# FFN weight folding stage: loads split into a ring of eight pieces, loops unrolled, biases loaded once

A Trainium2 kernel in raw Bass, reviewed for correctness before it was run.

## The reference

~~~python
import numpy as np
import jax
import jax.numpy as jnp
def _softmax(x, axis=-1):
    return jax.nn.softmax(x, axis=axis)
def _gelu(x):
    return jax.nn.gelu(x, approximate=True)
def _silu(x):
    return jax.nn.silu(x)
def _sigmoid(x):
    return jax.nn.sigmoid(x)
def _layernorm(x, axis=-1, eps=1e-05):
    m = jnp.mean(x, axis=axis, keepdims=True)
    v = jnp.var(x, axis=axis, keepdims=True)
    return (x - m) / jnp.sqrt(v + eps)
def _scatter_add(tgt, idx, src, axis=0):
    return tgt.at[idx].add(src)
def _segment_sum(src, seg, n):
    return jax.ops.segment_sum(src, seg, n)
kernel_name = 'mk_hybrid_d1_jaxref_r4_beceff'
def setup_inputs(seed: int=0):
    np.random.seed(seed)
    _w = jnp.asarray
    def _L0_attn_a_setup():
        import jax, jax.numpy as jnp
        import numpy as np
        import math
        _OFFSETS = list(range(41)) + [128, 96, 384]
        key = jax.random.key(seed)
        B, T, C, H = (1, 512, 256, 16)
        HD = C // H
        J = len(_OFFSETS)
        k0, k1, k2, k3 = jax.random.split(key, 4)
        x = jax.random.normal(k0, (B, T, C), jnp.float32)
        w_qkv = jax.random.normal(k1, (C, 3 * C), jnp.float32) / math.sqrt(C)
        w_out = jax.random.normal(k2, (C, C), jnp.float32) / math.sqrt(C)
        delta_vals = jnp.log1p(jnp.asarray(_OFFSETS, jnp.float32))
        alphas = jnp.concatenate([jnp.linspace(0.2, 2.0, H - 1) * 1.5, jnp.array([1.0], jnp.float32)])
        pos_bias = -delta_vals[:, None] * alphas[None, :]
        scale_embed = 0.05 * jax.random.normal(k3, (J, HD), jnp.float32)
        if_gain = jnp.ones((H,), jnp.float32)
        return {'x': x, 'w_qkv': w_qkv, 'w_out': w_out, 'pos_bias': pos_bias, 'scale_embed': scale_embed, 'if_gain': if_gain}
    _L0_attn_a_in = _L0_attn_a_setup()
    def _L0_attn_b_setup():
        import jax, jax.numpy as jnp
        import numpy as np
        B, L, D = (2, 512, 256)
        H = 16
        DH = D // H
        def rope_tables(seq_len, dim):
            inv_freq = 1.0 / 10000.0 ** (jnp.arange(0, dim, 2, dtype=jnp.float32) / dim)
            t = jnp.arange(seq_len, dtype=jnp.float32)
            freqs = jnp.outer(t, inv_freq)
            emb = jnp.concatenate([freqs, freqs], -1)
            return (jnp.cos(emb), jnp.sin(emb))
        def rotate_half(x):
            x1, x2 = (x[..., :x.shape[-1] // 2], x[..., x.shape[-1] // 2:])
            return jnp.concatenate([-x2, x1], axis=-1)
        key = jax.random.key(seed)
        k1, k2, k3 = jax.random.split(key, 3)
        x = jax.random.normal(k1, (B, L, D), dtype=jnp.float32)
        Wqkv = jax.random.normal(k2, (D, 3 * D), dtype=jnp.float32) / np.sqrt(D)
        Wo = jax.random.normal(k3, (D, D), dtype=jnp.float32) / np.sqrt(D)
        return {'x': x, 'Wqkv': Wqkv, 'Wo': Wo}
    _L0_attn_b_in = _L0_attn_b_setup()
    def _L0_ffn_setup():
        import jax, jax.numpy as jnp
        import numpy as np
        NUM_GEMMS = 8
        HIDDEN = 256
        INTER = 1024
        key = jax.random.key(seed)
        k_x, k_w1, k_b1, k_w2, k_b2 = jax.random.split(key, 5)
        x = jax.random.normal(k_x, (8, 512, HIDDEN), dtype=jnp.float32)
        s1 = 1.0 / np.sqrt(HIDDEN)
        s2 = 1.0 / np.sqrt(INTER)
        W1 = jax.random.uniform(k_w1, (NUM_GEMMS, INTER, HIDDEN), jnp.float32, -s1, s1)
        b1 = jax.random.uniform(k_b1, (NUM_GEMMS, INTER), jnp.float32, -s1, s1)
        W2 = jax.random.uniform(k_w2, (NUM_GEMMS, HIDDEN, INTER), jnp.float32, -s2, s2)
        b2 = jax.random.uniform(k_b2, (NUM_GEMMS, HIDDEN), jnp.float32, -s2, s2)
        return {'x': x, 'W1': W1, 'b1': b1, 'W2': W2, 'b2': b2}
    _L0_ffn_in = _L0_ffn_setup()
    _d = {'L0_attn_a_x': _L0_attn_a_in['x'], 'L0_attn_a_w_qkv': _L0_attn_a_in['w_qkv'], 'L0_attn_a_w_out': _L0_attn_a_in['w_out'], 'L0_attn_a_pos_bias': _L0_attn_a_in['pos_bias'], 'L0_attn_a_scale_embed': _L0_attn_a_in['scale_embed'], 'L0_attn_a_if_gain': _L0_attn_a_in['if_gain'], 'L0_attn_b_Wqkv': _L0_attn_b_in['Wqkv'], 'L0_attn_b_Wo': _L0_attn_b_in['Wo'], 'L0_ffn_W1': _L0_ffn_in['W1'], 'L0_ffn_b1': _L0_ffn_in['b1'], 'L0_ffn_W2': _L0_ffn_in['W2'], 'L0_ffn_b2': _L0_ffn_in['b2']}
    _x0 = _d['L0_attn_a_x']
    _d['L0_attn_a_x'] = jax.random.normal(jax.random.fold_in(jax.random.key(seed), 1), (2, 2048, 256), dtype=_x0.dtype)
    del _x0
    return _d
def reference(L0_attn_a_x, L0_attn_a_w_qkv, L0_attn_a_w_out, L0_attn_a_pos_bias, L0_attn_a_scale_embed, L0_attn_a_if_gain, L0_attn_b_Wqkv, L0_attn_b_Wo, L0_ffn_W1, L0_ffn_b1, L0_ffn_W2, L0_ffn_b2):
    def _L0_attn_a_ref(x, w_qkv, w_out, pos_bias, scale_embed, if_gain):
        import jax, jax.numpy as jnp
        import numpy as np
        import math
        _OFFSETS = list(range(41)) + [128, 96, 384]
        B, T, C = x.shape
        H = if_gain.shape[0]
        HD = C // H
        deltas = jnp.asarray(_OFFSETS)
        qkv = x @ w_qkv
        q, k, v = jnp.split(qkv, 3, axis=-1)
        q = q.reshape(B, T, H, HD).transpose(0, 2, 1, 3)
        k = k.reshape(B, T, H, HD).transpose(0, 2, 1, 3)
        v = v.reshape(B, T, H, HD).transpose(0, 2, 1, 3)
        idx = jnp.arange(T)[:, None] - deltas[None, :]
        valid = idx >= 0
        idxc = jnp.maximum(idx, 0)
        k_g = k[:, :, idxc]
        v_g = v[:, :, idxc]
        k_mod = k_g * (1.0 + scale_embed)
        scale = 1.0 / math.sqrt(HD)
        scores = jnp.einsum('bhtd,bhtjd->bhtj', q, k_mod) * scale
        scores = scores + pos_bias.T[None, :, None, :]
        scores = jnp.where(valid[None, None], scores, jnp.finfo(scores.dtype).min)
        attn = jax.nn.softmax(scores, axis=-1)
        out = jnp.einsum('bhtj,bhtjd->bhtd', attn, v_g)
        out = out * if_gain[None, :, None, None]
        out = out.transpose(0, 2, 1, 3).reshape(B, T, C)
        return out @ w_out
    def _L0_attn_b_ref(x, Wqkv, Wo):
        import jax, jax.numpy as jnp
        import numpy as np
        B, L, D = (2, 512, 256)
        H = 16
        DH = D // H
        def rope_tables(seq_len, dim):
            inv_freq = 1.0 / 10000.0 ** (jnp.arange(0, dim, 2, dtype=jnp.float32) / dim)
            t = jnp.arange(seq_len, dtype=jnp.float32)
            freqs = jnp.outer(t, inv_freq)
            emb = jnp.concatenate([freqs, freqs], -1)
            return (jnp.cos(emb), jnp.sin(emb))
        def rotate_half(x):
            x1, x2 = (x[..., :x.shape[-1] // 2], x[..., x.shape[-1] // 2:])
            return jnp.concatenate([-x2, x1], axis=-1)
        b, l, d = x.shape
        qkv = (x @ Wqkv).reshape(b, l, 3, H, DH)
        q, k, v = (qkv[:, :, 0], qkv[:, :, 1], qkv[:, :, 2])
        cos, sin = rope_tables(l, DH)
        cos = cos[:, None, :]
        sin = sin[:, None, :]
        q = q * cos + rotate_half(q) * sin
        k = k * cos + rotate_half(k) * sin
        scale = DH ** (-0.5)
        scores = jnp.einsum('bqhd,bkhd->bhqk', q, k) * scale
        attn = jax.nn.softmax(scores, axis=-1)
        out = jnp.einsum('bhqk,bkhd->bqhd', attn, v)
        out = out.reshape(b, l, d)
        return out @ Wo
    def _L0_ffn_ref(x, W1, b1, W2, b2):
        import jax, jax.numpy as jnp
        import numpy as np
        NUM_GEMMS = 8
        HIDDEN = 256
        INTER = 1024
        orig_shape = x.shape
        token_num = int(np.prod(orig_shape[:-1]))
        m = token_num // NUM_GEMMS
        xg = x.reshape(NUM_GEMMS, m, HIDDEN)
        h1 = jnp.einsum('gmh,goh->gmo', xg, W1) + b1[:, None, :]
        h2 = jnp.einsum('gmo,gho->gmh', h1, W2) + b2[:, None, :]
        return h2.reshape(orig_shape)
    x = L0_attn_a_x
    x = x + _L0_attn_a_ref(_layernorm(x, axis=-1), L0_attn_a_w_qkv, L0_attn_a_w_out, L0_attn_a_pos_bias, L0_attn_a_scale_embed, L0_attn_a_if_gain)
    x = x + _L0_ffn_ref(_layernorm(x, axis=-1), L0_ffn_W1, L0_ffn_b1, L0_ffn_W2, L0_ffn_b2)
    x = x + _L0_attn_b_ref(_layernorm(x, axis=-1), L0_attn_b_Wqkv, L0_attn_b_Wo)
    x = x + _L0_ffn_ref(_layernorm(x, axis=-1), L0_ffn_W1, L0_ffn_b1, L0_ffn_W2, L0_ffn_b2)
    return x
_drawn_inputs = setup_inputs
def setup_inputs(seed=0):
    import zlib
    import numpy as np
    out = dict(_drawn_inputs(seed))
    spreads = {'L0_attn_a_if_gain': (1.0, 0.2)}
    factors = {'L0_attn_a_scale_embed': 3.544}
    for name, (base, spread) in spreads.items():
        noise = np.random.default_rng([zlib.crc32(name.encode()), seed]).standard_normal(out[name].shape)
        drawn = base * np.exp(spread * noise) if base else spread * noise
        out[name] = jnp.asarray(drawn.astype(out[name].dtype))
    for name, factor in factors.items():
        out[name] = (out[name] * factor).astype(out[name].dtype)
    return out
~~~

## The kernel before

This version passed the check below.

Parts that the change does not touch are left out, as marked.

~~~python
from contextlib import ExitStack
from itertools import accumulate
import numpy as np
import concourse.bass as bass
from concourse import mybir
F32 = mybir.dt.float32
BF16 = mybir.dt.bfloat16
ALU = mybir.AluOpType
ACT = mybir.ActivationFunctionType
AX_X = mybir.AxisListType.X
P = 128
BATCH, T, C = 2, 2048, 256
H, HD = 16, 16
KC = C // P
CH = 512
NCH = T // CH
TILES = CH // P
ORDER = list(range(40, -1, -1)) + [41, 42, 43]
OFFSETS = list(range(40, -1, -1)) + [128, 96, 384]
J = len(OFFSETS)
NEAR = 41
PAD = 384
GRP, HG = 4, H // 4
SLOT = 32
INTER = 1024
NG = 8
EPS = 1e-5
PARTS = 3
BANK_J = 16
BANKS = [min(BANK_J, J - BANK_J * k) for k in range((J + BANK_J - 1) // BANK_J)]
Q_STACK = [0, 0, 0, 1, 1, 2]
K_STACK = [0, 1, 2, 0, 1, 0]
KROWS = 6 * HD
PRODUCTS = [(c, bank, r, g) for c in range(KC) for bank in range(len(BANKS)) for r in range(4)
            for g in range(BANKS[bank] // 4)]
POOL_SHARE = 42
ON_POOL = [(k * POOL_SHARE) % len(PRODUCTS) < POOL_SHARE for k in range(len(PRODUCTS))]
N_DVE, N_POOL = ON_POOL.count(False), ON_POOL.count(True)
RING = 6
VRING = 12
SUMMED = []
for _unit in range(KC * len(BANKS)):
    _n = sum(1 for c, bank, _, _ in PRODUCTS if c * len(BANKS) + bank <= _unit)
    SUMMED.append((ON_POOL[:_n].count(False), ON_POOL[:_n].count(True)))
END = len(PRODUCTS)
QUADS = []
for _m, (_c, _bank, _r, _g) in enumerate(PRODUCTS):
    if _g == 0:
        QUADS.append([])
    QUADS[-1].append(_m)
RANK = [ON_POOL[:_m].count(ON_POOL[_m]) for _m in range(END)]
def fold_ffn(nc, W1, W2T, b1, b2, mt_d, bc_d):
    OC = INTER // P
    with ExitStack() as ctx:
        sb = lambda n, s, d: ctx.enter_context(nc.sbuf_tensor(n, s, d))
        sem = lambda n: ctx.enter_context(nc.semaphore(n))
        w1 = sb("w1", [P, 2, OC, C], F32)
        w2 = sb("w2", [P, 2, OC, C], F32)
        b1s = sb("b1s", [P, 2, OC], F32)
        b2s = sb("b2s", [1, 2, C], F32)
        mt = sb("mt", [P, 2, KC, C], F32)
        bc = sb("bc", [1, 2, C], F32)
        acc = sb("acc", [P, 2, C], F32)
        column = sb("column", [P, 1], F32)
        ps = ctx.enter_context(nc.psum_tensor("fold_ps", [P, 2, 4, CH], F32))
        loaded = [sem("fold_loaded0"), sem("fold_loaded1")]
        mm_done, evac, stored = sem("fold_mm"), sem("fold_evac"), sem("fold_stored")
        start, weighted, acc_step = sem("fold_start"), sem("fold_weighted"), sem("fold_acc_step")
        block = ctx.enter_context(nc.Block())
        @block.sync
        def _(sp):
            with sp.Fori(0, NG // 2) as i:
                for s in range(2):
                    g = i * 2 + s
                    sp.wait_ge(evac, i * 2 + s + 1)
                    sp.dma_start(w1[:, s], W1[g].rearrange("(k p) n -> p k n", p=P)).then_inc(loaded[s], 16)
                    sp.dma_start(w2[:, s], W2T[g].rearrange("(k p) n -> p k n", p=P)).then_inc(loaded[s], 16)
                    sp.dma_start(b1s[:, s], b1[g]).then_inc(loaded[s], 16)
                    sp.dma_start(b2s[:, s], b2[g].unsqueeze(0)).then_inc(loaded[s], 16)
        @block.tensor
        def _(pe):
            pe.wait_ge(start, 1)
            pe.sem_inc(mm_done, 2)
            with pe.Fori(0, NG // 2) as i:
                for s in range(2):
                    pe.wait_ge(loaded[s], i * 64 + 64)
                    pe.wait_ge(evac, i * 2 + s + 1)
                    for m in range(KC):
                        for k in range(OC):
                            pe.matmul(ps[:, s, m, 0:C], w1[:, s, k, m * P:(m + 1) * P], w2[:, s, k, :],
                                      start=(k == 0), stop=(k == OC - 1))
                    pe.wait_ge(weighted, i * 2 + s + 1)
                    pe.matmul(ps[0:1, s, 2, 0:C], column[:, :], acc[:, s, :], start=True, stop=True).then_inc(mm_done, 1)
        @block.vector
        def _(dve):
            dve.memset(column[:, :], 1.0).then_inc(start, 1)
            dve.sem_inc(evac, 2)
            dve.sem_inc(stored, 64)
            with dve.Fori(0, NG // 2) as i:
                for s in range(2):
                    dve.wait_ge(loaded[s], i * 64 + 64)
                    for k in range(OC):
                        if k == 0:
                            step = dve.tensor_scalar(acc[:, s, :], w2[:, s, k, :], b1s[:, s, k:k + 1], None, ALU.mult)
                        else:
                            step = dve.scalar_tensor_tensor(out=acc[:, s, :], in0=w2[:, s, k, :], scalar=b1s[:, s, k:k + 1],
                                                            in1=acc[:, s, :], op0=ALU.mult, op1=ALU.add)
                        if k < OC - 1:
                            step.then_inc(acc_step, 1)
                            dve.wait_ge(acc_step, (i * 2 + s) * (OC - 1) + (k + 1))
                    step.then_inc(weighted, 1)
                    dve.wait_ge(mm_done, i * 2 + s + 3)
                    dve.wait_ge(stored, i * 64 + 64)
                    dve.tensor_copy(mt[:, s], ps[:, s, 0:KC, 0:C])
                    dve.tensor_tensor(bc[:, s], ps[0:1, s, 2, 0:C], b2s[:, s], ALU.add).then_inc(evac, 1)
        @block.scalar
        def _(act):
            with act.Fori(0, NG // 2) as i:
                for s in range(2):
                    g = i * 2 + s
                    act.wait_ge(evac, i * 2 + s + 3)
                    act.dma_start(mt_d[g + 1].rearrange("(k p) n -> p k n", p=P), mt[:, s]).then_inc(stored, 16)
                    act.dma_start(bc_d[g + 1].unsqueeze(0), bc[:, s]).then_inc(stored, 16)
            act.dma_start(mt_d[0].rearrange("(k p) n -> p k n", p=P), mt[:, 1]).then_inc(stored, 16)
            act.dma_start(bc_d[0].unsqueeze(0), bc[:, 1]).then_inc(stored, 16)
            act.wait_ge(stored, 64 + 32 * NG + 32)
class LayerNorm:
    def __init__(self, sb, sem, PS, ones, spread, eps):
        self.PS, self.ones, self.spread, self.eps = PS, ones, spread, eps
        self.xm = sb("xm", [P, KC, CH], F32)
        self.sq = sb("sq", [P, KC, CH], F32)
        self.sd = sb("sd", [P, P], F32)
        self.rs = sb("rs", [P, P], F32)
        self.xn = sb("xn", [P, KC, CH], F32)
        (self.mean_ps, self.centered, self.squared, self.var_ps, self.sd_ready, self.rs_ready, self.rs_ps,
         self.xn_ready) = (sem(n) for n in ("mean_ps", "centered", "squared", "var_ps", "sd_ready", "rs_ready",
                                            "rs_ps", "xn_ready"))
    def wide(self, bank):
        return self.PS[:, bank, :].unsqueeze(1).broadcast_to([P, KC, CH])
    def mean(self, pe, banks, x):
        for k in range(KC):
            mm = pe.matmul(self.PS[:, banks[0], :], self.ones[:, :], x[:, k, :], start=(k == 0), stop=(k == KC - 1))
        mm.then_inc(self.mean_ps, 1)
    def center(self, dve, n, banks, x):
        dve.wait_ge(self.mean_ps, n)
        dve.tensor_tensor(self.xm[:, :, :], x[:, :, :], self.wide(banks[0]), ALU.subtract).then_inc(self.centered, 1)
    def square(self, act, n):
        act.wait_ge(self.centered, n)
        act.activation(self.sq[:, :, :], self.xm[:, :, :], ACT.Square).then_inc(self.squared, 1)
    def var(self, pe, n, banks):
        pe.wait_ge(self.squared, n)
        for k in range(KC):
            for q in range(TILES):
                mm = pe.matmul(self.PS[SLOT * q:SLOT * (q + 1), banks[1], 0:P], self.ones[:, 0:SLOT],
                               self.sq[:, k, q * P:(q + 1) * P], start=(k == 0), stop=(k == KC - 1))
        mm.then_inc(self.var_ps, 1)
    def root(self, act, n, banks):
        act.wait_ge(self.var_ps, n)
        act.activation(self.sd[:, :], self.PS[:, banks[1], 0:P], ACT.Sqrt, bias=self.eps[:, 0:1]).then_inc(self.sd_ready, 1)
    def inverse(self, dve, n):
        dve.wait_ge(self.sd_ready, n)
        dve.reciprocal(self.rs[:, :], self.sd[:, :]).then_inc(self.rs_ready, 1)
    def back(self, pe, n, banks):
        pe.wait_ge(self.rs_ready, n)
        for q in range(TILES):
            mm = pe.matmul(self.PS[:, banks[0], q * P:(q + 1) * P], self.spread[:, q, :], self.rs[:, :],
                           start=True, stop=True)
        mm.then_inc(self.rs_ps, 1)
    def normalise(self, dve, n, banks):
        dve.wait_ge(self.rs_ps, n)
        dve.tensor_tensor(self.xn[:, :, :], self.xm[:, :, :], self.wide(banks[0]), ALU.mult).then_inc(self.xn_ready, 1)
SLOTS = len(QUADS)
UNITS = 8
SKEW = P + NEAR - 1
# ... lines 175 to 177 left out
STEPS = [(4 * x + 4, "scores", x) for x in range(6)] + unit_steps() + [
# ... lines 179 to 181 left out
    (31, "load_tail", 0), (40, "load_angles", 0),
    (42, "y", 0), (43, "y", 1), (43, "add", 0), (44, "t_mean", 0), (45, "t_center", 0), (46, "t_var", 0), (47, "t_inverse", 0),
    (48, "t_back", 0), (49, "t_normalise", 0), (50, "ffn", 0), (51, "ffn", 1), (51, "update", 0), (51, "store_x", 0),
    (52, "t_mean", 1), (53, "t_center", 1), (54, "t_var", 1), (55, "t_inverse", 1), (56, "t_back", 1), (57, "t_normalise", 1),
# ... lines 186 to 188 left out
LAST_SLOT = NG * SLOTS + 44
def steps_in(slot):
    for at, step, arg in STEPS:
        j = (slot - at) // SLOTS
        if (slot - at) % SLOTS == 0 and 0 <= j < NG:
            yield j, step, arg
class Norm:
    def __init__(self, sb, sem, PS, bank, ones, spread, eps, name):
        self.PS, self.bank, self.ones, self.spread, self.eps = PS, bank, ones, spread, eps
        self.xm = sb(name + "xm", [P, KC, CH], F32)
        self.sd = sb(name + "sd", [P, P], F32)
        self.rs = sb(name + "rs", [P, P], F32)
        (self.mean_ps, self.centered, self.squared, self.var_ps, self.sd_ready, self.rs_ready, self.rs_ps,
         self.xn_ready) = (sem(name + n) for n in ("mean_ps", "centered", "squared", "var_ps", "sd_ready", "rs_ready",
                                                   "rs_ps", "xn_ready"))
    def wide(self):
        return self.PS[:, self.bank, :].unsqueeze(1).broadcast_to([P, KC, CH])
    def mean(self, pe, x):
        for k in range(KC):
            mm = pe.matmul(self.PS[:, self.bank, :], self.ones[:, :], x[:, k, :], start=(k == 0), stop=(k == KC - 1))
        mm.then_inc(self.mean_ps, 1)
    def center(self, dve, n, x):
        dve.wait_ge(self.mean_ps, n)
# ... lines 212 to 215 left out
    def var(self, pe, n, sq):
        pe.wait_ge(self.squared, n)
        for k in range(KC):
            for q in range(TILES):
                mm = pe.matmul(self.PS[SLOT * q:SLOT * (q + 1), self.bank, 0:P], self.ones[:, 0:SLOT],
                               sq[:, k, q * P:(q + 1) * P], start=(k == 0), stop=(k == KC - 1))
        mm.then_inc(self.var_ps, 1)
    def root(self, act, n):
        act.wait_ge(self.var_ps, n)
# ... lines 225 to 228 left out
    def back(self, pe, n):
        pe.wait_ge(self.rs_ready, n)
        for q in range(TILES):
            mm = pe.matmul(self.PS[:, self.bank, q * P:(q + 1) * P], self.spread[:, q, :], self.rs[:, :],
                           start=True, stop=True)
        mm.then_inc(self.rs_ps, 1)
    def normalise(self, dve, n):
        dve.wait_ge(self.rs_ps, n)
        dve.tensor_tensor(self.xm[:, :, :], self.xm[:, :, :], self.wide(), ALU.mult).then_inc(self.xn_ready, 1)
def head_slots(v):
    return v.rearrange("p (n s d) -> p n s d", s=4, d=HD)[:, :, 0:4:3, :]
def local_stage(nc, I, D):
    with ExitStack() as ctx:
        sb = lambda n, s, d: ctx.enter_context(nc.sbuf_tensor(n, s, d))
        sem = lambda n: ctx.enter_context(nc.semaphore(n))
        PS = ctx.enter_context(nc.psum_tensor("PSa", [P, 8, CH], F32))
        Q_BANK, SC_BANK, L_BANK, TURN_BANK, TAIL_BANK = (0, 1), 2, 3, (4, 5), (6, 7)
# ... lines 246 to 287 left out
        vb = sb("vb", [P, TILES, H, SLOT], F32)
        first_ld, const_ld, filled, made, cleared = (
            sem(n) for n in ("first_ld", "const_ld", "filled", "made", "cleared"))
        head_ld, k_ps, k_sb, q_ps, q_sb, v_ps, v_sb = (
            sem(n) for n in ("head_ld", "k_ps", "k_sb", "q_ps", "q_sb", "v_ps", "v_sb"))
        v96_ld = [sem("v96_ld0"), sem("v96_ld1")]
        skew_ld = [sem("skew_ld0"), sem("skew_ld1")]
        prod_d_ready, prod_d_used, prod_p_ready, prod_p_used, sc_sb = (
            sem(n) for n in ("prod_d_ready", "prod_d_used", "prod_p_ready", "prod_p_used", "sc_sb"))
        l_ps, masked, lg_shifted, exp_ready, attn_ready, dve_step = (
            sem(n) for n in ("l_ps", "masked", "lg_shifted", "exp_ready", "attn_ready", "dve_step"))
# ... lines 299 to 310 left out
        N_CONST = 7 + 8
# ... lines 312 to 318 left out
        def _(sp):
# ... lines 320 to 327 left out
            const(pbias[:, :, :], I["pos_bias"])
            sp.wait_ge(filled, 1)
            for h in range(8):
                const(se_t[HD * h:HD * (h + 1), :], I["se_t"])
            const(ident[:, :], I["ident"])
            const(vmask[:, :, :], I["vmask"])
            const(gain[:, :], I["gain"].partition_broadcast(P))
            sp.wait_ge(filled, 2)
            for b in range(2):
                sp.dma_start(D["skew"][b, 0:P * 8 * SKEW].rearrange("(t n) -> t n", t=P),
# ... lines 338 to 340 left out
            sp.wait_ge(cleared, 32)
            def step(j, what, i):
                w, cols = j * UNITS + i, slice((j + 1) * CH, (j + 2) * CH)
                if what == "load_head":
# ... lines 345 to 357 left out
                elif what == "skew":
# ... lines 359 to 365 left out
                    rows = skew[0:P * 8 * SKEW].rearrange("(t h s) -> t h s", t=P, h=8)
                    sp.dma_start(own[:, w % 2, :, :], rows[:, :, NEAR - 1:]).then_inc(skew_ld[w % 2], 16)
                    sp.dma_start(prev[0:NEAR - 1, w % 2, :, P - NEAR + 1:], rows[0:NEAR - 1, :, 0:NEAR - 1]).then_inc(skew_ld[w % 2], 16)
                elif what == "load_tail":
                    need(sp, x_stored, 16 * j)
                    need(sp, tn.centered, 2 * j)
                    sp.dma_start(xc[:, :, :], I["xT"][:, cols].rearrange("(k p) t -> p k t", p=P)).then_inc(tail_ld, 16)
                    sp.dma_start(mtc[:, :, :], D["mt_d"][j + 1].rearrange("(k p) n -> p k n", p=P)).then_inc(tail_ld, 16)
                    sp.dma_start(bcc[:, :], D["bc_d"][j + 1].rearrange("(k p) -> p k", p=P),
                                 allow_slow_non_contiguous=True).then_inc(tail_ld, 16)
                elif what == "load_angles":
                    need(sp, qkb_read, 4 * j)
# ... lines 378 to 386 left out
            for slot in range(-SLOTS // 2, LAST_SLOT):
                for j, what, i in steps_in(slot):
                    step(j, what, i)
            sp.wait_ge(x_stored, 16 * NG)
            sp.wait_ge(vb_stored, 16 * NG)
            for s in range(2):
                sp.wait_ge(qparts_stored[s], 32 * NG)
        @block.gpsimd
        def _(pool):
            pool.memset(ones[:, :], 1.0 / C)
            pool.memset(eps[:, :], EPS).then_inc(filled, 1)
            pool.memset(own[:, :, :, :], 0.0)
            pool.memset(prev[:, :, :, :], 0.0).then_inc(filled, 1)
            pool.memset(kT[:, :, 0:PAD], 0.0)
            pool.memset(sj[:, :, :], 0.0).then_inc(filled, 1)
            pool.memset(vr[:, :, :], 0.0).then_inc(filled, 1)
            pool.memset(vb[:, :, :, :], 0.0).then_inc(filled, 1)
            pool.wait_ge(filled, 5)
            pool.memset(vb[:, :, :, HD:HD + 1], 1.0).then_inc(filled, 1)
            pool.wait_ge(const_ld, 16 * N_CONST)
            pool.tensor_scalar(se_w[:, :], se_t[:, :], HD ** -0.5, HD ** -0.5, ALU.mult, ALU.add).then_inc(made, 1)
            pool.wait_ge(made, 1)
            for r in range(4):
                view = sj[:, :, :].rearrange("p (a r) (s h) -> p a r s h", r=4, s=4)[:, :, r, r, :]
                weight = se_w[:, :].rearrange("p (a r) -> p a r", r=4)[:, :, r]
                pool.tensor_tensor(view, weight.unsqueeze(2).broadcast_to([P, J // 4, 8]),
                                   hmask[:, :].unsqueeze(1).broadcast_to([P, J // 4, 8]), ALU.mult).then_inc(made, 1)
            def products(j, s):
                if s % (SLOTS // 2) == 0:
                    pool.wait_ge(q_sb, j * 2 + s // (SLOTS // 2) + 1)
                for m in QUADS[s]:
                    if ON_POOL[m]:
# ... lines 419 to 421 left out
                        col = (j % NCH) * CH + PAD - OFFSETS[BANK_J * bank + 4 * g + r]
                        pool.tensor_tensor(prod_p[:, n % RING, :], qT[:, c, :], kT[:, c, col:col + CH], ALU.mult).then_inc(prod_p_ready, 1)
            def far_sum(j, i):
                w, c, tile = j * UNITS + i, i // 4, j * TILES + i % 4
# ... lines 426 to 431 left out
                for f, src in enumerate((v_tile(tile - 1)[:, heads], v96[:, i % 4, c, :], v_tile(tile - 3)[:, heads])):
                    weight = attn[:, w % 2, :, NEAR + f:NEAR + f + 1].broadcast_to([P, 8, HD]).rearrange("p (n s) d -> p n s d", s=2)
                    pool.tensor_tensor(part if f else total, weight, head_slots(src), ALU.mult).then_inc(far_step, 1)
                    if f:
                        pool.wait_ge(far_step, w * 5 + 2 * f)
                        pool.tensor_tensor(total, total, part, ALU.add).then_inc(far_step, 1)
                        pool.wait_ge(far_step, w * 5 + 2 * f + 1)
                pool.sem_inc(far_ready, 1)
# ... lines 440 to 446 left out
        def _(pe):
            pe.wait_ge(filled, 1)
            pe.wait_ge(first_ld, 32)
            def products(j, s):
# ... lines 451 to 468 left out
            def project_tokens(bank, weight, x, first):
# ... lines 470 to 473 left out
                return mm
            def step(j, what, i):
                w, c, tile = j * UNITS + i, i // 4, j * TILES + i % 4
                if what == "h_mean":
# ... lines 478 to 523 left out
                elif what == "pv":
                    pe.wait_ge(turn_sb, 2 * w + 2)
                    pe.wait_ge(edge_sb, w + 1)
                    pe.wait_ge(far_ready, w + 1)
                    pe.wait_ge(masked, min(w + 3, NG * UNITS))
                    need(pe, o_sb, w)
                    for near in range(2):
# ... lines 531 to 537 left out
                    pe.matmul(PS[:, L_BANK, 0:P], far[:, w % 2, :, :].rearrange("p h d -> p (h d)"), ident[:, :],
                              start=False, stop=True).then_inc(pv_ps, 1)
                elif what == "y":
                    if i == 0:
# ... lines 542 to 555 left out
                elif what == "qk":
# ... lines 557 to 560 left out
                    for half in range(2):
                        u = 2 * i + half
                        mm = project(PS[:, TAIL_BANK[half], :], wqkv_b[:, :, u * P:(u + 1) * P], tn.xm)
                    mm.then_inc(qkb_ps, 1)
                elif what == "values":
                    if i == 0:
# ... lines 567 to 577 left out
        def _(act):
            act.wait_ge(filled, 1)
            QKD = [D["q_d"], D["k_d"]]
            def cast(j, i, part):
                act.wait_ge(rope_rest, j * 8 + 2 * i + part + 1)
                act.copy(qparts[:, i % 2, part, :], rope_q[:, i % 2, :]).then_inc(rope_cast, 1)
            def step(j, what, i):
                w, c, u = j * UNITS + i, i // 4, i % 4
                if what == "h_center":
# ... lines 587 to 602 left out
                elif what == "scores":
# ... lines 604 to 607 left out
                    act.activation(sc[0:rows, i, :], PS[0:rows, SC_BANK, :], ACT.Identity,
                                   bias=pbias[0:rows, i // 3, i % 3:i % 3 + 1]).then_inc(sc_sb, 1)
                elif what == "soft":
                    act.wait_ge(lg_shifted, w + 1)
# ... lines 612 to 644 left out
            for slot in range(-SLOTS // 2, LAST_SLOT):
                if slot == 0:
                    act.wait_ge(filled, 6)
                    act.wait_ge(const_ld, 16 * N_CONST)
                for j, what, i in steps_in(slot):
                    step(j, what, i)
        @block.vector
        def _(dve):
            def products(j, s):
                if s % (SLOTS // 2) == 0:
                    dve.wait_ge(q_sb, j * 2 + s // (SLOTS // 2) + 1)
                for m in QUADS[s]:
                    if not ON_POOL[m]:
# ... lines 658 to 661 left out
                        dve.tensor_tensor(prod_d[:, n % RING, :], PS[:, Q_BANK[c], :], kT[:, c, col:col + CH],
                                          ALU.mult).then_inc(prod_d_ready, 1)
            def step(j, what, i):
                w, c = j * UNITS + i, i // 4
                if what == "h_center":
# ... lines 667 to 671 left out
                elif what == "soft":
# ... lines 673 to 675 left out
                    dve.tensor_tensor(lg[:, :, :], PS[:, L_BANK, 0:8 * J].rearrange("p (h j) -> p h j", h=8), mask,
                                      ALU.add).then_inc(masked, 1)
                    dve.wait_ge(masked, w + 1)
                    dve.tensor_reduce(red[:, 0, :], lg[:, :, :], AX_X, ALU.max).then_inc(dve_step, 1)
# ... lines 680 to 682 left out
                elif what == "weights":
                    dve.wait_ge(exp_ready, w + 1)
                    a = attn[:, w % 2, :, :]
                    dve.tensor_reduce(red[:, 1, :], a, AX_X, ALU.add).then_inc(dve_step, 1)
                    dve.wait_ge(dve_step, 4 * w + 2)
                    dve.reciprocal(red[:, 2, :], red[:, 1, :]).then_inc(dve_step, 1)
                    dve.wait_ge(dve_step, 4 * w + 3)
                    dve.tensor_tensor(red[:, 3, :], red[:, 2, :], gain[:, 8 * c:8 * c + 8], ALU.mult).then_inc(dve_step, 1)
                    dve.wait_ge(dve_step, 4 * w + 4)
                    dve.tensor_tensor(a, a, red[:, 3, :].unsqueeze(2).broadcast_to([P, 8, J]), ALU.mult).then_inc(attn_ready, 1)
                elif what == "add":
                    dve.wait_ge(tail_ld, 48 * j + 48)
                    dve.wait_ge(y_ps, 2 * j + 2)
                    dve.tensor_tensor(xc[:, :, :], xc[:, :, :], PS[:, 6:8, :], ALU.add).then_inc(x_updated, 1)
                elif what == "t_center":
                    tn.center(dve, 2 * j + i + 1, xc)
# ... lines 699 to 708 left out
                elif what == "rotate":
# ... lines 710 to 712 left out
                    dve.tensor_tensor(rope_a[:, :], low, cosc[:, :], ALU.mult)
                    dve.tensor_tensor(rope_b[:, :], high, sinc[:, :], ALU.mult).then_inc(qkb_read, 1)
                    dve.wait_ge(qkb_read, j * 4 + i + 1)
                    need(dve, qparts_stored[i % 2], j * 32 + 16 * (i // 2))
                    dve.tensor_tensor(rope_q[:, i % 2, :], rope_a[:, :], rope_b[:, :],
                                      ALU.add if i % 2 else ALU.subtract).then_inc(rope_rest, 1)
                elif what == "rest":
                    dve.wait_ge(rope_cast, j * 8 + 2 * i + 1)
# ... lines 721 to 725 left out
            for slot in range(-SLOTS // 2, LAST_SLOT):
                if slot == 0:
                    dve.wait_ge(filled, 6)
                    dve.wait_ge(const_ld, 16 * N_CONST)
                if 0 <= slot < NG * SLOTS:
# ... lines 731 to 733 left out
def full_attention(nc, D):
    KT = T // P
    NGROUP = BATCH * HG
    ITERS = NGROUP * NCH
    MAXU = GRP * TILES * NCH
    PER_STEP = MAXU // KT
    AHEAD = 4
    CARRY = AHEAD * PER_STEP
    QK_LOADS = 16 * 6 * (1 + NCH)
    LOOP = []
# ... lines 744 to 750 left out
    PLAN = [op for step in LOOP for op in step]
    START = [("max", 0, u) for u in range(CARRY)]
    LAST = [[("sum", 0)] if kk == 2 else [("sum", 1)] if kk == 6 else [] for kk in range(KT)]
    END_PLAN = [("sum", 0), ("sum", 1)] * 2
    assert len(PLAN) % 3 == 1 and len(START) % 3 == 1
    with ExitStack() as ctx:
        sb = lambda n, s, d: ctx.enter_context(nc.sbuf_tensor(n, s, d))
        sem = lambda n: ctx.enter_context(nc.semaphore(n))
        ps_s = ctx.enter_context(nc.psum_tensor("ps_s", [P, 2, 2, CH], F32))
        ps_m = ctx.enter_context(nc.psum_tensor("ps_m", [P, 3, CH], F32))
        ps_o = ctx.enter_context(nc.psum_tensor("ps_o", [P, CH], F32))
# ... lines 762 to 789 left out
        def first_k(eng, stack):
            for i in stack:
                eng.dma_start(ks[HD * i:HD * (i + 1), 0, :, :],
                              D["k_d"][K_STACK[i], :, 0:GRP, CH:CH + T]).then_inc(k0_ld, 16)
        def first_q(eng, chunks, loaded):
            for n in chunks:
                for i in range(6):
                    eng.dma_start(qs[HD * i:HD * (i + 1), n, :, :],
                                  D["q_d"][Q_STACK[i], :, 0:GRP, (1 + n) * CH:(2 + n) * CH]).then_inc(loaded, 16)
        @block.sync
        def _(sp):
# ... lines 801 to 812 left out
        def _(pool):
            pool.memset(ou[:, :], 1.0).then_inc(filled, 1)
            pool.memset(pr[:, 1, :, :], 1.0).then_inc(filled, 1)
            pool.memset(nmp[:, :, :], 0.0).then_inc(filled, 1)
            pool.wait_ge(filled, 3)
            def load_qk(b, g, G):
                heads = bass.ds(g * GRP, GRP)
# ... lines 820 to 828 left out
                pool.sem_inc(qk_ready, 1)
            def load_v(b, g, first, last, loaded):
                pool.dma_start(vg[:, first:last, :, :].rearrange("p k j d -> p k (j d)"),
                               D["vb_d"][bass.ds(b * T + (CH + first * P), (last - first) * P), bass.ds(g * (GRP * SLOT), GRP * SLOT)]
                               .rearrange("(k p) n -> p k n", p=P)).then_inc(loaded, 16)
            def outs(x):
                pool.wait_ge(on_ready, x + 1)
# ... lines 836 to 866 left out
        def _(pe):
            pe.wait_ge(const_ld, 48)
            pe.wait_ge(filled, 3)
            pe.sem_inc(pv_done, 1)
            def bank_free(x, plan, pos):
# ... lines 872 to 881 left out
            def max_unit(x, u, pos, nq, nslot):
                j, qt, kc = unit_place(u)
                pe.matmul(ps_m[:, pos % 3, :], qs[0:KROWS, bass.ds(nq, 1), j, qt * P:(qt + 1) * P].rearrange("p a t -> p (a t)"),
                          ks[0:KROWS, bass.ds(nslot, 1), j, kc * CH:(kc + 1) * CH].rearrange("p a t -> p (a t)"),
                          start=True, stop=True).then_inc(m_ps, 1)
            def sums(x, pos, part, n=None):
                if part == 0:
                    pe.wait_ge(o_sb, (x if n is None else n) + 1)
                    for q in range(TILES):
                        mm = pe.matmul(ps_m[SLOT * q:SLOT * (q + 1), pos % 3, 0:P], sel[:, :], ou[:, q * P:(q + 1) * P],
                                       start=True, stop=True)
                else:
                    pe.wait_ge(orc_ready, (x if n is None else n) + 1)
                    for q in range(TILES):
                        mm = pe.matmul(ps_m[:, pos % 3, q * P:(q + 1) * P], spread[:, q, :], orc[:, :],
                                       start=True, stop=True)
                mm.then_inc(m_ps, 1)
            def max_rows(x, pos):
                pe.wait_ge(nmp_ready, x + 1)
                pe.transpose(ps_m[:, pos % 3, 0:P // 2].bitcast(BF16),
                             nmp[:, :, :].rearrange("p s n -> p (s n)"), identb[:, :]).then_inc(m_ps, 1)
            def weigh(kt, ready):
                pe.wait_ge(p_ready, ready)
                for j in range(GRP):
                    mm = pe.matmul(ps_o[SLOT * j:SLOT * (j + 1), :], vg[:, kt, j, :], pr[:, kt % 2, j, :],
                                   start=(kt == 0), stop=(kt == KT - 1), skip_group_check=True)
                mm.then_inc(pv_done, 1)
                return mm
            def fill(x, plan, pos, sets):
# ... lines 911 to 918 left out
            def iteration(x, steps, plan, q, slot, group, sets, groups):
                pos = 0
                pe.wait_ge(neg_ld, x * 16)
                for kk in range(KT):
# ... lines 923 to 927 left out
                    for pair in range(2):
                        pe.wait_ge(p_ready, x * (2 * KT) + (2 * kk + pair + 1 - 2 * KT))
                        for jj in range(2):
                            j = 2 * pair + jj
                            mm = pe.matmul(ps_s[:, pair, jj, :],
                                           ks[:, bass.ds(slot, 1), j, kk * P:(kk + 1) * P].rearrange("p a t -> p (a t)"),
                                           qs[:, bass.ds(q, 1), j, :].rearrange("p a t -> p (a t)"),
                                           start=True, stop=True)
                        mm.then_inc(s_ps, 1)
                        if left > 1:
                            fill(x, plan, pos, sets)
# ... lines 939 to 974 left out
        def _(act):
            first_k(act, range(3, 6))
            first_q(act, (0,), k0_ld)
            act.wait_ge(filled, 3)
            act.sem_inc(p_ready, 2)
            def take_output(x):
# ... lines 981 to 996 left out
        def _(dve):
            dve.wait_ge(filled, 3)
            dve.sem_inc(o_sb, 1)
            def max_unit(x, u, pos):
                dve.wait_ge(m_ps, taken(x) + (pos + 1))
                j, qt, kc = unit_place(u)
                return dve.tensor_reduce(mx[:, j * TILES + qt, kc:kc + 1], ps_m[:, pos % 3, :], AX_X, ALU.max).then_inc(m_read, 1)
            def sums(x, pos, part, n=None):
                dve.wait_ge(m_ps, taken(x) + (pos + 1))
                if part == 0:
                    dve.reciprocal(orc[:, :], ps_m[:, pos % 3, 0:P]).then_inc(orc_ready, 1)
                else:
                    n = x if n is None else n
                    if not isinstance(n, int) or n:
                        dve.wait_ge(o_stored, n * 16)
                    dve.tensor_tensor(on[:, :], ou[:, :], ps_m[:, pos % 3, :], ALU.mult).then_inc(on_ready, 1)
            def max_parts(x):
                NS = 5
                def after(n):
                    dve.wait_ge(nm_step, x * NS + n)
                dve.wait_ge(m_read, x * MAXU + MAXU)
                dve.tensor_reduce(nm[:, :], mx[:, :, :], AX_X, ALU.max, negate=True).then_inc(nm_step, 1)
                after(1)
                yield
# ... lines 1021 to 1059 left out
def final_stage(nc, I, D, out):
    with ExitStack() as ctx:
        sb = lambda n, s, d: ctx.enter_context(nc.sbuf_tensor(n, s, d))
        sem = lambda n: ctx.enter_context(nc.semaphore("f_" + n))
        PS = ctx.enter_context(nc.psum_tensor("PSf", [P, 8, CH], F32))
# ... lines 1065 to 1076 left out
        BANKS_LN = (4, 5)
        PAIRS = NG // 2
        block = ctx.enter_context(nc.Block())
        @block.sync
        def _(sp):
# ... lines 1082 to 1089 left out
            for s in range(2):
                sp.wait_ge(stored[s], 16 * PAIRS)
        @block.gpsimd
        def _(pool):
            pool.memset(eps[:, :], EPS).then_inc(filled, 1)
            pool.memset(ones[:, :], 1.0 / C).then_inc(filled, 1)
            with pool.Fori(0, PAIRS) as i:
                for s in range(2):
                    it = i * 2 + s
                    pool.wait_ge(stored[s], i * 16)
                    pool.dma_start(xc[:, s], D["x_d"][:, bass.ds(it * CH + CH, CH)]
                                   .rearrange("(k p) t -> p k t", p=P)).then_inc(rest_ld[s], 16)
                    pool.dma_start(mtc[:, s], D["mt_d"][it + 1].rearrange("(k p) n -> p k n", p=P)).then_inc(rest_ld[s], 16)
                    pool.dma_start(bcc[:, s], D["bc_d"][it + 1].rearrange("(k p) -> p k", p=P),
                                   allow_slow_non_contiguous=True).then_inc(rest_ld[s], 16)
        @block.tensor
        def _(pe):
            pe.sem_inc(y_ps, 4)
            def project(i, s, m):
                if m == 0:
                    pe.wait_ge(o_ld[s], i * (16 * HG) + 16 * HG)
                for g in range(HG):
                    mm = pe.matmul(PS[:, 2 * s + m, :], wo[:, g, m * P:(m + 1) * P], oT[:, s, g, :],
                                   start=(g == 0), stop=(g == HG - 1))
                mm.then_inc(y_ps, 1)
            def pair(i, last):
                for s in range(2):
# ... lines 1117 to 1128 left out
                    for m in range(KC):
                        for k in range(KC):
                            mm = pe.matmul(PS[:, 6 + m, :], mtc[:, s, k, m * P:(m + 1) * P], ln.xn[:, k, :],
                                           start=(k == 0), stop=(k == KC - 1))
                        mm.then_inc(ffn_ps, 1)
            pe.wait_ge(filled, 2)
            pe.wait_ge(const_ld, 32)
            for m in range(KC):
# ... lines 1137 to 1141 left out
        def _(act):
            act.dma_start(spread[:, :, :], I["spread"]).then_inc(const_ld, 16)
            act.wait_ge(filled, 2)
            with act.Fori(0, PAIRS) as i:
                for s in range(2):
# ... lines 1147 to 1150 left out
                    act.dma_start(out[:, bass.ds(i * (2 * CH) + s * CH, CH)].rearrange("(k p) t -> p k t", p=P),
                                  xc[:, s]).then_inc(stored[s], 16)
        @block.vector
        def _(dve):
            def add(i, s):
                dve.wait_ge(rest_ld[s], i * 48 + 48)
                dve.wait_ge(y_ps, i * 4 + (2 * s + 6))
                dve.tensor_tensor(xc[:, s], xc[:, s], PS[:, 2 * s:2 * s + KC, :], ALU.add).then_inc(x_added, 1)
            def pair(i, last):
                for s in range(2):
# ... lines 1161 to 1175 left out
def build(nc, I, out):
    dram = lambda n, s, d: nc.dram_tensor(n, s, d, kind="Internal").ap()
    D = {
# ... lines 1179 to 1216 left out
def kernel(**inputs):
# ... lines 1218 to 1237 left out
    I = {n: nc.dram_tensor("in_" + n, v.shape, mybir.dt.from_np(v.dtype), kind="ExternalInput").ap()
         for n, v in arrays.items()}
    out = nc.dram_tensor("out_T", (C, tokens), F32, kind="ExternalOutput").ap()
# ... lines 1241 to 1244 left out
~~~

## The change

The folding stage multiplies each group's two FFN weight matrices into one 256×256 matrix and folds the biases into one row. This version streams the weights as 32 quarter-group pieces through an eight-deep SBUF ring, so that matmuls start once the first piece lands, and the bias weighting once the biases have landed too. All biases arrive in two loads, the loops are unrolled in Python, and each group's output is taken after the next group's weighting. The copies into slot 0 of `mt_d` and `bc_d` are dropped because readers use slots 1 to 8.

~~~diff
--- before.py
+++ after.py
@@ -50,81 +50,106 @@
     QUADS[-1].append(_m)
 RANK = [ON_POOL[:_m].count(ON_POOL[_m]) for _m in range(END)]
 def fold_ffn(nc, W1, W2T, b1, b2, mt_d, bc_d):
     OC = INTER // P
+    PIECES = 4
+    KP = OC // PIECES
+    DEPTH = 8
     with ExitStack() as ctx:
         sb = lambda n, s, d: ctx.enter_context(nc.sbuf_tensor(n, s, d))
         sem = lambda n: ctx.enter_context(nc.semaphore(n))
-        w1 = sb("w1", [P, 2, OC, C], F32)
-        w2 = sb("w2", [P, 2, OC, C], F32)
-        b1s = sb("b1s", [P, 2, OC], F32)
-        b2s = sb("b2s", [1, 2, C], F32)
+        w1 = sb("w1", [P, DEPTH, KP, C], F32)
+        w2 = sb("w2", [P, DEPTH, KP, C], F32)
+        b1s = sb("b1s", [P, NG, OC], F32)
+        b2s = sb("b2s", [1, NG, C], F32)
         mt = sb("mt", [P, 2, KC, C], F32)
         bc = sb("bc", [1, 2, C], F32)
         acc = sb("acc", [P, 2, C], F32)
         column = sb("column", [P, 1], F32)
         ps = ctx.enter_context(nc.psum_tensor("fold_ps", [P, 2, 4, CH], F32))
-        loaded = [sem("fold_loaded0"), sem("fold_loaded1")]
-        mm_done, evac, stored = sem("fold_mm"), sem("fold_evac"), sem("fold_stored")
-        start, weighted, acc_step = sem("fold_start"), sem("fold_weighted"), sem("fold_acc_step")
+        w_ld = [sem("fold_w_ld" + str(n)) for n in range(DEPTH)]
+        b_ld, filled, piece_used, weighted, acc_step, acc_ready, mm_done, evac = (
+            sem("fold_" + n) for n in ("b_ld", "filled", "piece_used", "weighted", "acc_step", "acc_ready", "mm_done", "evac"))
+        stored = [sem("fold_stored0"), sem("fold_stored1")]
         block = ctx.enter_context(nc.Block())
         @block.sync
         def _(sp):
-            with sp.Fori(0, NG // 2) as i:
-                for s in range(2):
-                    g = i * 2 + s
-                    sp.wait_ge(evac, i * 2 + s + 1)
-                    sp.dma_start(w1[:, s], W1[g].rearrange("(k p) n -> p k n", p=P)).then_inc(loaded[s], 16)
-                    sp.dma_start(w2[:, s], W2T[g].rearrange("(k p) n -> p k n", p=P)).then_inc(loaded[s], 16)
-                    sp.dma_start(b1s[:, s], b1[g]).then_inc(loaded[s], 16)
-                    sp.dma_start(b2s[:, s], b2[g].unsqueeze(0)).then_inc(loaded[s], 16)
+            def piece(i):
+                g, k = i // PIECES, i % PIECES * KP
+                n = i % DEPTH
+                rows = slice(k * P, (k + KP) * P)
+                if i >= DEPTH:
+                    sp.wait_ge(piece_used, i - DEPTH + 1)
+                    sp.wait_ge(weighted, i - DEPTH + 1)
+                sp.dma_start(w1[:, n], W1[g, rows, :].rearrange("(k p) n -> p k n", p=P)).then_inc(w_ld[n], 16)
+                sp.dma_start(w2[:, n], W2T[g, rows, :].rearrange("(k p) n -> p k n", p=P)).then_inc(w_ld[n], 16)
+            for i in range(NG * PIECES):
+                piece(i)
+                if i == 1:
+                    sp.dma_start(b1s[:, :, :], b1.rearrange("g p k -> p g k"), allow_slow_non_contiguous=True).then_inc(b_ld, 16)
+                    sp.dma_start(b2s[:, :, :], b2.unsqueeze(0)).then_inc(b_ld, 16)
         @block.tensor
         def _(pe):
-            pe.wait_ge(start, 1)
-            pe.sem_inc(mm_done, 2)
-            with pe.Fori(0, NG // 2) as i:
-                for s in range(2):
-                    pe.wait_ge(loaded[s], i * 64 + 64)
-                    pe.wait_ge(evac, i * 2 + s + 1)
+            pe.wait_ge(filled, 1)
+            for g in range(NG):
+                s = g % 2
+                if g >= 2:
+                    pe.wait_ge(evac, g - 1)
+                for q in range(PIECES):
+                    i = g * PIECES + q
+                    n = i % DEPTH
+                    pe.wait_ge(w_ld[n], 32 * (i // DEPTH + 1))
                     for m in range(KC):
-                        for k in range(OC):
-                            pe.matmul(ps[:, s, m, 0:C], w1[:, s, k, m * P:(m + 1) * P], w2[:, s, k, :],
-                                      start=(k == 0), stop=(k == OC - 1))
-                    pe.wait_ge(weighted, i * 2 + s + 1)
-                    pe.matmul(ps[0:1, s, 2, 0:C], column[:, :], acc[:, s, :], start=True, stop=True).then_inc(mm_done, 1)
+                        for k in range(KP):
+                            mm = pe.matmul(ps[:, s, m, 0:C], w1[:, n, k, m * P:(m + 1) * P], w2[:, n, k, :],
+                                           start=(q == 0 and k == 0), stop=(q == PIECES - 1 and k == KP - 1))
+                    mm.then_inc(piece_used, 1)
+                pe.wait_ge(acc_ready, g + 1)
+                pe.matmul(ps[0:1, s, 2, 0:C], column[:, :], acc[:, s, :], start=True, stop=True).then_inc(mm_done, 1)
         @block.vector
         def _(dve):
-            dve.memset(column[:, :], 1.0).then_inc(start, 1)
-            dve.sem_inc(evac, 2)
-            dve.sem_inc(stored, 64)
-            with dve.Fori(0, NG // 2) as i:
-                for s in range(2):
-                    dve.wait_ge(loaded[s], i * 64 + 64)
-                    for k in range(OC):
-                        if k == 0:
-                            step = dve.tensor_scalar(acc[:, s, :], w2[:, s, k, :], b1s[:, s, k:k + 1], None, ALU.mult)
-                        else:
-                            step = dve.scalar_tensor_tensor(out=acc[:, s, :], in0=w2[:, s, k, :], scalar=b1s[:, s, k:k + 1],
-                                                            in1=acc[:, s, :], op0=ALU.mult, op1=ALU.add)
-                        if k < OC - 1:
-                            step.then_inc(acc_step, 1)
-                            dve.wait_ge(acc_step, (i * 2 + s) * (OC - 1) + (k + 1))
-                    step.then_inc(weighted, 1)
-                    dve.wait_ge(mm_done, i * 2 + s + 3)
-                    dve.wait_ge(stored, i * 64 + 64)
-                    dve.tensor_copy(mt[:, s], ps[:, s, 0:KC, 0:C])
-                    dve.tensor_tensor(bc[:, s], ps[0:1, s, 2, 0:C], b2s[:, s], ALU.add).then_inc(evac, 1)
+            dve.memset(column[:, :], 1.0).then_inc(filled, 1)
+            def output(g):
+                s = g % 2
+                dve.wait_ge(mm_done, g + 1)
+                if g >= 2:
+                    dve.wait_ge(stored[s], 32 * (g // 2))
+                dve.tensor_copy(mt[:, s], ps[:, s, 0:KC, 0:C])
+                dve.tensor_tensor(bc[:, s], ps[0:1, s, 2, 0:C], b2s[:, g], ALU.add).then_inc(evac, 1)
+            dve.wait_ge(b_ld, 32)
+            for g in range(NG):
+                s = g % 2
+                if g >= 2:
+                    dve.wait_ge(mm_done, g - 1)
+                for k in range(OC):
+                    i = g * PIECES + k // KP
+                    if k % KP == 0:
+                        dve.wait_ge(w_ld[i % DEPTH], 32 * (i // DEPTH + 1))
+                    if k:
+                        dve.wait_ge(acc_step, g * OC + k)
+                    w = w2[:, i % DEPTH, k % KP, :]
+                    if k == 0:
+                        step = dve.tensor_scalar(acc[:, s, :], w, b1s[:, g, k:k + 1], None, ALU.mult)
+                    else:
+                        step = dve.scalar_tensor_tensor(out=acc[:, s, :], in0=w, scalar=b1s[:, g, k:k + 1], in1=acc[:, s, :],
+                                                        op0=ALU.mult, op1=ALU.add)
+                    step.then_inc(acc_step, 1)
+                    if k % KP == KP - 1:
+                        dve.wait_ge(acc_step, g * OC + k + 1)
+                        dve.sem_inc(weighted, 1)
+                dve.sem_inc(acc_ready, 1)
+                if g:
+                    output(g - 1)
+            output(NG - 1)
         @block.scalar
         def _(act):
-            with act.Fori(0, NG // 2) as i:
-                for s in range(2):
-                    g = i * 2 + s
-                    act.wait_ge(evac, i * 2 + s + 3)
-                    act.dma_start(mt_d[g + 1].rearrange("(k p) n -> p k n", p=P), mt[:, s]).then_inc(stored, 16)
-                    act.dma_start(bc_d[g + 1].unsqueeze(0), bc[:, s]).then_inc(stored, 16)
-            act.dma_start(mt_d[0].rearrange("(k p) n -> p k n", p=P), mt[:, 1]).then_inc(stored, 16)
-            act.dma_start(bc_d[0].unsqueeze(0), bc[:, 1]).then_inc(stored, 16)
-            act.wait_ge(stored, 64 + 32 * NG + 32)
+            for g in range(NG):
+                s = g % 2
+                act.wait_ge(evac, g + 1)
+                act.dma_start(mt_d[g + 1].rearrange("(k p) n -> p k n", p=P), mt[:, s]).then_inc(stored[s], 16)
+                act.dma_start(bc_d[g + 1].unsqueeze(0), bc[:, s]).then_inc(stored[s], 16)
+            for s in range(2):
+                act.wait_ge(stored[s], 32 * (NG // 2))
 class LayerNorm:
     def __init__(self, sb, sem, PS, ones, spread, eps):
         self.PS, self.ones, self.spread, self.eps = PS, ones, spread, eps
         self.xm = sb("xm", [P, KC, CH], F32)
~~~

## The check

The check is the build for the chip, then a run in the instruction-level simulator with its race detector on. The run must end, and the outputs must be finite and agree with the reference within bounds. The ways it can end:

A. it passes
B. a data race: two accesses to the same memory (SBUF, PSUM or DRAM) that nothing orders, a PSUM bank conflict among them
C. a semaphore race: a wait that different increments can meet, or an increment or clear that is not ordered with a wait and can change what the wait sees
D. deadlock or hang: instructions wait on each other for ever, whether the build finds the cycle, the simulator stops, or the run times out
E. NaN or inf turns up in an output or on the way
F. wrong values: finite, but they differ from the reference by more than the check allows
G. a read of memory that was never written or still holds another tile's data, or an access out of bounds
H. the build refuses the kernel: no space, an operand or instruction that the hardware rules do not allow, or a check of the builder such as low-precision accumulation
I. the chip stops the program with an error

## The review, before the run

The change is confined to `fold_ffn`, so the review traces its ring, its PSUM slots and its semaphores.

**Weight ring (`w1`, `w2`, eight slots).** SP writes; PE reads both and DVE reads `w2`. Piece i reuses the slot of piece i-8 after `sp.wait_ge(piece_used, i - DEPTH + 1)` and the same wait on `weighted`.
- `piece_used` is attached to the last matmul of each piece, so piece i-8 brings it to i-7, which is the value awaited.
- `weighted` rises once per piece, after `dve.wait_ge(acc_step, g * OC + k + 1)`. The bare `sem_inc` therefore follows completion of the reads, not just their dispatch.

**`w_ld[n]`.** Each piece adds 2×16 and both readers wait for 32·(i//8+1). The next pair on that semaphore is issued only after both readers passed their wait and used the data. No later increment can satisfy an earlier wait.

**`acc`.** Step k of group g waits for `acc_step` ≥ 8g+k, exactly the number of earlier steps. Reuse two groups later waits for `mm_done` ≥ g-1, which is the bias matmul of group g-2. PE reads `acc` after `acc_ready` ≥ g+1, raised after the eighth step is confirmed complete.

**PSUM.** `ps` is [P,2,4,512] fp32, so each (s, m) pair is one 2 KiB bank.
- The m=0 and m=1 groups now stay open together across four pieces. They sit in different banks, so the start flag of one cannot clear the other's bits; the Trainium skill's PSUM page limits that clearing to the bank written.
- `start` is true only at q=0, k=0, and `stop` only at q=3, k=1, for each m. Each bank sums all eight k blocks.
- PE re-enters slot s after `evac` ≥ g-1, meaning `output(g-2)` is finished. While DVE evacuates group g, PE can only be in the other slot's four banks.

**Output buffers.** For g≥2, `output` waits for `stored[s]` ≥ 32·(g//2), which counts every earlier pair of stores from that slot. ACT stores after `evac` ≥ g+1. The increment sits on the `bc` add, after the `mt` copy on the same engine, as in the earlier passing version. The closing wait is 32·4=128 per slot, and each slot gets four pairs.

**Deadlock.** DVE weights 0, weights 1, outputs 0, weights 2, and so on.
- PE group g needs `output(g-2)`, which follows weighting of g-1.
- Weighting g-1 needs pieces whose slots held group g-3, and PE finishes that group without anything from g-1.
- At the first reuse, piece 8 needs only piece 0 consumed by both engines.
- `output(g-2)` needs stores of g-4 and the bias matmul of g-2, both earlier. No cycle appears.

**Shapes.**
- `W1[g, rows, :]` becomes [128,2,256], matching `w1[:, n]`. Rows start at (i%4)·256, matching k = 2q and 2q+1.
- `b1[g]` was loaded as [P,OC], so `"g p k -> p g k"` gives [P,8,8].
- `b2.unsqueeze(0)` is [1,8,256]. DVE waits for `b_ld` ≥ 32 before any use.

**Space.** The two rings still take 16 KiB each per partition. `b2s` grows to 8 KiB. Eighteen semaphores are named here, which is modest.

**Dropped stores.** `mt_d[0]` and `bc_d[0]` are now unwritten. The visible readers use `D["mt_d"][j + 1]` and `D["mt_d"][it + 1]`, with j and it from 0 to 7, and likewise for `bc_d`. Slot 0 has no visible reader.

**Stage end.** Every load is awaited by a consumer and every store by ACT. The last eight `piece_used` increments have no waiter, but the awaited `mm_done` follows them in PE order.

**Numerics.** The fp32 products and the summation order over k are unchanged.

The place deserving the least trust is the dropped slot 0, because some reading code is not shown. After it comes the pair of interleaved accumulation groups.

Chances: A 93%, B 2%, C 1%, D 1%, E 0.5%, F 0.5%, G 1%, H 1%, I 0%.

Forecast: A

## The result

The version passed the check. It also gave the right result on a Trainium2 chip.

## Why

The check passed and the chip gave the right result, so the orderings read from the code stand. No run with a line removed is shown; the effects described below for altered lines were not run.

**Ring slots.** SP overwrites slot `i % DEPTH` only after `sp.wait_ge(piece_used, i - DEPTH + 1)` and the same wait on `weighted`.
- For piece 8 both waits ask for 1, which means PE and DVE are done with piece 0. For piece 31 they ask for 24, which means piece 23.
- PE's increment rides on the last matmul of the piece.
- DVE's is a bare `dve.sem_inc(weighted, 1)`, safe because `dve.wait_ge(acc_step, g * OC + k + 1)` stands before it. The Trainium skill's PSUM page says that a sequencer-only increment follows dispatch, not completion. Without that wait, SP could overwrite `w2` while the last step still read it. `acc_ready` leans on the same wait, at k = 7.

**Load semaphores.** Each slot has its own `w_ld[n]`, and a use adds 32. The second use of a slot is issued only after both readers finished the first, so the wait `32 * (i // DEPTH + 1)` cannot be met before both of that piece's loads have landed. One semaphore for the whole ring would let the partial counts of later pieces meet an earlier wait.

**Accumulation across pieces.** `start=(q == 0 and k == 0)` is true once per bank and group, so four pieces of two blocks sum to all eight. Had the condition stayed `k == 0`, each piece would have restarted the sum and only the last quarter would remain. The m = 0 and m = 1 groups are now open together. `ps` has a 512-column fp32 row for each (s, m), so each group has a 2 KiB bank to itself and one start leaves the other's sum alone.

**`acc` and PSUM reuse.** DVE rewrites `acc[:, s]` for group g after `mm_done` ≥ g-1, which is the bias matmul of group g-2. PE re-enters the PSUM slot after `evac` ≥ g-1, which is `output(g-2)`. One less in the `evac` wait would permit an overwrite during a read. The `mm_done` wait at the head of a group repeats one that DVE has already passed: `output(g-2)`, called at the end of group g-1, waits for the same `mm_done` ≥ g-1.

**Output staging.** `stored` is now one semaphore per slot. `output(g)` waits for `32 * (g // 2)`, the total of all earlier stores from that slot. With one shared semaphore and a wait this small, stores from the other slot could have met it.

**Progress.** In DVE's code order, weighting of g-1 comes before `output(g-2)`. PE waits for that output at the head of group g. The weighting needs pieces whose slots last held group g-3, which PE finishes before it reaches group g. It also needs the bias matmul of g-3, again earlier. So the late `output` call closes no cycle.

**Dropped slot 0.** The visible readers index `mt_d` and `bc_d` with `j + 1` or `it + 1`, from 1 to 8. The finite and correct outputs agree that nothing that matters reads slot 0.

The evidence does not show how much slack any wait has, nor which of them ever blocked in practice. It settles nothing about speed, since no timing is shown.

## On a chip

The skill's PSUM page says that two engines in one PSUM bank and quadrant at once raise an error and corrupt data. Here the chip run gave the right result; that PE and DVE work in different slots' banks rests on the `evac` and `mm_done` waits in the code.

## The review in hindsight

The forecast was right. The deciding step was the ring trace: "`piece_used` is attached to the last matmul of each piece, so piece i-8 brings it to i-7, which is the value awaited", together with the remark that the bare `sem_inc` on `weighted` follows a wait on `acc_step`. The review also closed the new risk of two open accumulation groups by placing them in separate banks.

It gave least trust to the unwritten slot 0, where the visible indices 1 to 8 were already good evidence. No real flaw shows in its counts: 18 semaphores and 128 as the final store count per slot both follow from the code.

## What to carry to other kernels

When a double buffer becomes a deeper ring of smaller pieces, recompute every reuse wait as the count that the piece one ring-depth earlier brings, for each reader separately. Check that the start flag is true for the first matmul of each accumulation group and for no later one across all the pieces, and that groups now open together do not share a bank and quadrant. A bare semaphore increment that reports engine work needs a wait on that work's completion, or an explicit drain, before it. Check that loads in flight together share a semaphore only where each wait on it asks for the total of all of them, as the two loads of one piece do here.
